# Phase-0 bf16 splitting moved from VectorE to GpSimd, and the router product moved from TensorE to VectorE in the FFN phase

A Trainium2 kernel in raw Bass, reviewed for correctness before it was run.

## The reference

~~~python
import numpy as np
import jax
import jax.numpy as jnp
def _softmax(x, axis=-1):
    return jax.nn.softmax(x, axis=axis)
def _gelu(x):
    return jax.nn.gelu(x, approximate=True)
def _silu(x):
    return jax.nn.silu(x)
def _sigmoid(x):
    return jax.nn.sigmoid(x)
def _layernorm(x, axis=-1, eps=1e-05):
    m = jnp.mean(x, axis=axis, keepdims=True)
    v = jnp.var(x, axis=axis, keepdims=True)
    return (x - m) / jnp.sqrt(v + eps)
def _scatter_add(tgt, idx, src, axis=0):
    return tgt.at[idx].add(src)
def _segment_sum(src, seg, n):
    return jax.ops.segment_sum(src, seg, n)
kernel_name = 'mk_gnn_ffn_d1_gnn_r8_8cf8da'
def setup_inputs(seed: int=0):
    np.random.seed(seed)
    _w = jnp.asarray
    def _rec_inputs():
        import jax
        import jax.numpy as jnp
        _gk = jax.random.key(seed)
        x = -0.0002117 + 1 * jax.random.normal(jax.random.fold_in(_gk, 1), (12500, 256), jnp.float32)
        src = jax.random.randint(jax.random.fold_in(_gk, 2), (200000,), 0, 12500, jnp.int32)
        dst = jnp.minimum((12500 * jax.random.uniform(jax.random.fold_in(_gk, 3), (200000,)) ** 2.0).astype(jnp.int32), 99999)
        _o = jnp.argsort(dst, stable=True)
        src = src[_o]
        dst = dst[_o]
        return (x, src, dst)
    x, src, dst = _rec_inputs()
    def _L0_gnn_setup():
        import jax, jax.numpy as jnp
        import numpy as np
        N_NODES = 12500
        N_EDGES = 200000
        D = 256
        def _sage_layer(x, src, dst, inv_deg, W_self, W_neigh, b):
            agg = jax.ops.segment_sum(x[src], dst, num_segments=N_NODES)
            mean = agg * inv_deg[:, None]
            return x @ W_self + mean @ W_neigh + b
        key = jax.random.key(seed)
        ks = jax.random.split(key, 16)
        inp = {'features': jax.random.normal(ks[0], (N_NODES, D), dtype=jnp.float32), 'src': jax.random.randint(ks[1], (N_EDGES,), 0, N_NODES, dtype=jnp.int32), 'dst': jax.random.randint(ks[2], (N_EDGES,), 0, N_NODES, dtype=jnp.int32)}
        scale = 1.0 / np.sqrt(D)
        for i in range(3):
            inp[f'W{i}_self'] = jax.random.normal(ks[3 + 4 * i], (D, D), dtype=jnp.float32) * scale
            inp[f'W{i}_neigh'] = jax.random.normal(ks[4 + 4 * i], (D, D), dtype=jnp.float32) * scale
            inp[f'b{i}'] = jnp.zeros((D,), dtype=jnp.float32)
        return inp
    _L0_gnn_all = _L0_gnn_setup()
    _L0_gnn_in = {k: v for k, v in _L0_gnn_all.items() if k in ('W0_self', 'W0_neigh', 'b0', 'W1_self', 'W1_neigh', 'b1', 'W2_self', 'W2_neigh', 'b2')}
    del _L0_gnn_all
    def _L0_ffn_setup():
        import jax, jax.numpy as jnp
        import numpy as np
        B, S, D = (8, 512, 256)
        H = 4 * D
        CAPACITY = 0.5
        key = jax.random.key(seed)
        ks = jax.random.split(key, 6)
        x = jax.random.normal(ks[0], (B, S, D), dtype=jnp.float32)
        attention_mask = jnp.zeros((B, 1, 1, S), dtype=jnp.float32)
        wr = jax.random.normal(ks[1], (D, 1), dtype=jnp.float32) * 0.02
        br = jnp.zeros((1,), dtype=jnp.float32)
        w1 = jax.random.normal(ks[2], (D, H), dtype=jnp.float32) * 0.02
        b1 = jnp.zeros((H,), dtype=jnp.float32)
        w2 = jax.random.normal(ks[3], (H, D), dtype=jnp.float32) * 0.02
        b2 = jnp.zeros((D,), dtype=jnp.float32)
        return {'x': x, 'attention_mask': attention_mask, 'wr': wr, 'br': br, 'w1': w1, 'b1': b1, 'w2': w2, 'b2': b2}
    _L0_ffn_all = _L0_ffn_setup()
    _L0_ffn_in = {k: v for k, v in _L0_ffn_all.items() if k in ('attention_mask', 'wr', 'br', 'w1', 'b1', 'w2', 'b2')}
    del _L0_ffn_all
    return {'x': x, 'src': src, 'dst': dst, 'L0_gnn_W0_self': _L0_gnn_in['W0_self'], 'L0_gnn_W0_neigh': _L0_gnn_in['W0_neigh'], 'L0_gnn_b0': _L0_gnn_in['b0'], 'L0_gnn_W1_self': _L0_gnn_in['W1_self'], 'L0_gnn_W1_neigh': _L0_gnn_in['W1_neigh'], 'L0_gnn_b1': _L0_gnn_in['b1'], 'L0_gnn_W2_self': _L0_gnn_in['W2_self'], 'L0_gnn_W2_neigh': _L0_gnn_in['W2_neigh'], 'L0_gnn_b2': _L0_gnn_in['b2'], 'L0_ffn_attention_mask': _L0_ffn_in['attention_mask'], 'L0_ffn_wr': _L0_ffn_in['wr'], 'L0_ffn_br': _L0_ffn_in['br'], 'L0_ffn_w1': _L0_ffn_in['w1'], 'L0_ffn_b1': _L0_ffn_in['b1'], 'L0_ffn_w2': _L0_ffn_in['w2'], 'L0_ffn_b2': _L0_ffn_in['b2']}
def reference(x, src, dst, L0_gnn_W0_self, L0_gnn_W0_neigh, L0_gnn_b0, L0_gnn_W1_self, L0_gnn_W1_neigh, L0_gnn_b1, L0_gnn_W2_self, L0_gnn_W2_neigh, L0_gnn_b2, L0_ffn_attention_mask, L0_ffn_wr, L0_ffn_br, L0_ffn_w1, L0_ffn_b1, L0_ffn_w2, L0_ffn_b2):
    import jax
    import jax.numpy as jnp
    def _L0_gnn_ref(features, src, dst, W0_self, W0_neigh, b0, W1_self, W1_neigh, b1, W2_self, W2_neigh, b2):
        import jax, jax.numpy as jnp
        import numpy as np
        N_NODES = 12500
        N_EDGES = 200000
        D = 256
        def _sage_layer(x, src, dst, inv_deg, W_self, W_neigh, b):
            agg = jax.ops.segment_sum(x[src], dst, num_segments=N_NODES)
            mean = agg * inv_deg[:, None]
            return x @ W_self + mean @ W_neigh + b
        deg = jax.ops.segment_sum(jnp.ones_like(src, dtype=features.dtype), dst, num_segments=N_NODES)
        inv_deg = 1.0 / jnp.maximum(deg, 1.0)
        h = _sage_layer(features, src, dst, inv_deg, W0_self, W0_neigh, b0)
        h = jax.nn.relu(h)
        h = _sage_layer(h, src, dst, inv_deg, W1_self, W1_neigh, b1)
        h = jax.nn.relu(h)
        h = _sage_layer(h, src, dst, inv_deg, W2_self, W2_neigh, b2)
        return h
    def _L0_ffn_ref(x, attention_mask, wr, br, w1, b1, w2, b2):
        import jax, jax.numpy as jnp
        import numpy as np
        B, S, D = (8, 512, 256)
        H = 4 * D
        CAPACITY = 0.5
        b, s, d = x.shape
        weights = (jnp.einsum('bsd,do->bso', x, wr) + br)[..., 0]
        k = max(1, int(CAPACITY * s))
        kk = k - 1 if k > 1 else 1
        _, idx = jax.lax.top_k(weights, k)
        sel_idx = idx[:, :kk]
        sel = jnp.take_along_axis(x, sel_idx[:, :, None], axis=1)
        h = jax.nn.gelu(jnp.einsum('bkd,dh->bkh', sel, w1) + b1)
        y = jnp.einsum('bkh,hd->bkd', h, w2) + b2
        w_sel = jnp.take_along_axis(weights, sel_idx, axis=1)
        y = y * w_sel[..., None]
        batch_idx = jnp.arange(b)[:, None]
        processed = jnp.zeros_like(x).at[batch_idx, sel_idx].set(y)
        return processed + x
    x = x + _L0_gnn_ref(_layernorm(x, axis=-1), src, dst, L0_gnn_W0_self, L0_gnn_W0_neigh, L0_gnn_b0, L0_gnn_W1_self, L0_gnn_W1_neigh, L0_gnn_b1, L0_gnn_W2_self, L0_gnn_W2_neigh, L0_gnn_b2)
    x = x + _L0_ffn_ref(_layernorm(x, axis=-1)[None], L0_ffn_attention_mask, L0_ffn_wr, L0_ffn_br, L0_ffn_w1, L0_ffn_b1, L0_ffn_w2, L0_ffn_b2)[0]
    return x
_drawn_inputs = setup_inputs
def setup_inputs(seed=0):
    import zlib
    import numpy as np
    out = dict(_drawn_inputs(seed))
    spreads = {'L0_gnn_b0': (0.0, 0.1),
     'L0_gnn_b1': (0.0, 0.1),
     'L0_gnn_b2': (0.0, 0.1),
     'L0_ffn_b1': (0.0, 0.8),
     'L0_ffn_b2': (0.0, 0.8)}
    factors = {'L0_ffn_wr': 3.464, 'L0_ffn_w1': 7.937, 'L0_ffn_w2': 7.428}
    for name, (base, spread) in spreads.items():
        noise = np.random.default_rng([zlib.crc32(name.encode()), seed]).standard_normal(out[name].shape)
        drawn = base * np.exp(spread * noise) if base else spread * noise
        out[name] = jnp.asarray(drawn.astype(out[name].dtype))
    for name, factor in factors.items():
        out[name] = (out[name] * factor).astype(out[name].dtype)
    return out
~~~

## The kernel before

This version passed the check below.

Parts that the change does not touch are left out, as marked.

~~~python
from contextlib import ExitStack
import numpy as np
import concourse.bass as bass
from concourse import mybir
ALU = mybir.AluOpType
ACT = mybir.ActivationFunctionType
AX = mybir.AxisListType
F32 = mybir.dt.float32
BF16 = mybir.dt.bfloat16
I32 = mybir.dt.int32
P = 128
PARTS = 3
GROUP = 4
RING = 16
RING_BLOCKS = RING // GROUP
LN_EPS = 1e-5
LAYERS = 3
PEEL = 6
LAST_LOOPED = 96
BATCH = 4
FIN_BUFS = 6
def gnn_ffn_program(nc, x, src, dst, w_self, w_neigh, b_gnn, wr, br, w1, b1, w2, b2, out):
    N, D = x.shape
    E = src.shape[0]
    H = w1.shape[1]
    KD, KH = D // P, H // P
    NT = -(-N // P)
    TAIL_ROWS = N - (NT - 1) * P
    TILES = -(-E // P)
    TAIL_EDGES = E - (TILES - 1) * P
    BLOCKS = -(-TILES // GROUP)
    TURN_TILES = 2 * RING
    PADDED = -(-TILES // TURN_TILES) * TURN_TILES
    PADDED_BLOCKS = PADDED // GROUP
    TURNS_PER_LAYER = PADDED // TURN_TILES
    PAIRS = BLOCKS + NT - 1
    CHUNKS = -(-PADDED // P)
    WHOLE = TILES // P
    SELECTED = max(1, N // 2) - 1
    DIGIT = 3
    TRIALS = 2 ** DIGIT - 1
    ROUNDS = (6, 6, 5)
    BATCHES = NT // BATCH + 1
    BLOCK_BITS = BLOCKS.bit_length()
# ... lines 45 to 50 left out
    table = [nc.dram_tensor(f"table{l}", (N, PARTS * D), BF16).ap() for l in range(LAYERS)]
    idx_dram = nc.dram_tensor("idx_dram", (P, PADDED + 2 * RING), I32).ap()
    yw_dram = nc.dram_tensor("yw_dram", (N, D), F32).ap()
    with ExitStack() as ctx:
        def sb(name, shape, dt=F32):
            return ctx.enter_context(nc.sbuf_tensor(name, shape, dt))
        def psum(name, shape):
            return ctx.enter_context(nc.psum_tensor(name, shape, F32))
        def sem(name):
            return ctx.enter_context(nc.semaphore(name))
        resid = sb("resid", [P, NT, D])
        gath = sb("gath", [P, RING, PARTS * D + 2], BF16)
        onehot = [sb(f"onehot{p}", [P, RING, P], BF16) for p in range(2)]
        dst_f = sb("dst_f", [P, GROUP * (2 ** BLOCK_BITS + 1)])
        idx_ring = sb("idx_ring", [P, 2, RING], I32)
        win_blocks = sb("win_blocks", [1, NT // 2], I32)
        w_gnn = sb("w_gnn", [P, KD, 2, 2 * D])
        w_gnn2 = sb("w_gnn2", [P, KD, 2 * D])
        w1_sb = w_gnn[:].rearrange("p k l n -> p k (l n)")
        w2_sb = sb("w2_sb", [P, KH, D])
        bias0 = sb("bias0", [P, KD])
        bias = sb("bias", [P, LAYERS - 1, D])
        b2_sb = sb("b2_sb", [P, D])
        b1_sb = sb("b1_sb", [P, KH])
        wr_sb = sb("wr_sb", [P, KD])
        br_sb = sb("br_sb", [P, 1])
        iota_row = sb("iota_row", [P, P])
        iota_col = sb("iota_col", [P, 1])
        window_ids = [sb(f"window_ids{p}", [P, P]) for p in range(2)]
        node_rev = sb("node_rev", [P, NT])
        window_base = sb("window_base", [P, NT])
        ident = sb("ident", [P, P])
        zeros = sb("zeros", [P, 2 * D], BF16)
        ones = sb("ones", [P, P])
        xb = [sb(f"xb{p}", [P, D]) for p in range(2)]
        feat = [sb(f"feat{p}", [P, D]) for p in range(2)]
        x1 = [sb(f"x1_{p}", [P, D]) for p in range(2)]
        featT = [sb(f"featT{p}", [P, KD, P]) for p in range(2)]
        split = [sb(f"split{p}", [P, PARTS, D], BF16) for p in range(2)]
        rest = sb("rest", [P, D])
        hidT = [sb(f"hidT{p}", [P, KH, P]) for p in range(2)]
        yw = [sb(f"yw{p}", [P, D]) for p in range(2)]
        stats4 = [sb(f"stats4_{p}", [P, BATCH, 6]) for p in range(2)]
# ... lines 94 to 119 left out
        FREE_WINDOWS = 48
        at = [FREE_WINDOWS * D]
        def scratch(cols, dt=F32):
            a = resid[:].rearrange("p n d -> p (n d)")[:, at[0]:at[0] + cols]
            at[0] += cols
# ... lines 125 to 185 left out
        base_ready = sem("base_ready")
        feat_ready = sem("feat_ready")
        tp_ready = sem("tp_ready")
        featT_ready = sem("featT_ready")
        mm_ready = sem("mm_ready")
        hi_ready = sem("hi_ready")
        rest_ready = sem("rest_ready")
        self_ready = sem("self_ready")
        mid_ready = sem("mid_ready")
        lo_ready = sem("lo_ready")
        stored = [sem(f"stored{p}") for p in range(2)]
        w1_loaded = sem("w1_loaded")
        f1_ready = sem("f1_ready")
        gelu_ready = sem("gelu_ready")
        y_ready = sem("y_ready")
        weight_ready = sem("weight_ready")
        ysum_ready = sem("ysum_ready")
        yw_ready = sem("yw_ready")
        yw_stored = [sem(f"yw_stored{p}") for p in range(2)]
        sel_step = sem("sel_step")
        part_ready = sem("part_ready")
        total_ready = sem("total_ready")
        fin_loaded = [sem(f"fin_loaded{k}") for k in range(FIN_BUFS)]
        fin_ready = sem("fin_ready")
        fin_stored = [sem(f"fin_stored{k}") for k in range(FIN_BUFS)]
        N_CONSTS = 10
        N_WEIGHTS = 16 * (2 * LAYERS + LAYERS + 5)
        def upto(phase, n):
            return n + ((phase - 1) * NT + 1)
        def turned(phase, n):
            return n + ((phase - 2) * NT + 1)
        def over_windows(eng, depth, slot):
            for w in range(PEEL):
# ... lines 219 to 224 left out
        def exists(n):
            return not isinstance(n, int) or 0 <= n < NT
        def earlier(half, p, delay):
            return half - (delay - p + 1) // 2
        def col(n):
            return bass.ds(n, 1) if not isinstance(n, int) else slice(n, n + 1)
        def window_rows(t, n):
# ... lines 232 to 242 left out
        TURNS = LAST_LOOPED // (FIN_BUFS * BATCH)
        def over_batches(eng, slot, first, last):
            if first == 0:
                for q in range(4):
# ... lines 247 to 252 left out
            if last > BATCHES // 4:
                for q in range(4):
                    slot(BATCHES // 4, q)
        def batch(turn, q, delay):
            b = turn * 4 + (q - delay)
            return None if isinstance(b, int) and not 0 <= b < BATCHES else b
        def batch_windows(b):
            n = b * BATCH
            return range(n, NT) if isinstance(b, int) and b == BATCHES - 1 else [n + i for i in range(BATCH)]
        def batch_turn(turn, q, delay, scale):
            return turn * scale + (scale if q >= delay else 0)
        def window_span(t, n):
# ... lines 265 to 267 left out
        def _(sp):
            def load_x(turn, q):
# ... lines 270 to 274 left out
                if isinstance(b, int) and b == BATCHES - 1:
                    sp.wait_ge(pad_ready, 1)
                    for k, n in enumerate(batch_windows(b)):
                        sp.wait_ge(x0_loaded[k], turn * 16)
                        sp.dma_start(resid[0:rows(n), n, :], window_rows(x, n)).then_inc(x0_loaded[k], 16)
                else:
                    sp.dma_start(resid[:, bass.ds(b * BATCH, BATCH), :], window_span(x, b * BATCH)
# ... lines 282 to 296 left out
                             dst[0:(BLOCKS - 1) * GROUP * P].rearrange("(b e) -> e b", e=GROUP * P)
                             [GROUP * P - 1:GROUP * P, :]).then_inc(last_loaded, 16)
            for l in range(LAYERS):
                w_l = w_gnn[:, :, l, :] if l < 2 else w_gnn2[:]
                for h, w in enumerate((w_neigh[l], w_self[l])):
                    sp.dma_start(w_l[:, :, h * D:(h + 1) * D],
                                 w.rearrange("(k p) n -> p k n", p=P)).then_inc(w_loaded, 16)
                if l:
                    sp.dma_start(bias[:, l - 1, :], b_gnn[l].partition_broadcast(P)).then_inc(w_loaded, 16)
            sp.dma_start(w2_sb[:], w2.rearrange("(k p) n -> p k n", p=P)).then_inc(w_loaded, 16)
            sp.dma_start(b2_sb[:], b2.partition_broadcast(P)).then_inc(w_loaded, 16)
            sp.dma_start(br_sb[:], br.partition_broadcast(P)).then_inc(w_loaded, 16)
            with nc.allow_non_contiguous_dma("small vectors onto the partitions"):
                sp.dma_start(b1_sb[:], b1.rearrange("(k p) -> p k", p=P)).then_inc(w_loaded, 16)
                sp.dma_start(bias0[:], b_gnn[0].rearrange("(k p) -> p k", p=P)).then_inc(w_loaded, 16)
                sp.dma_start(wr_sb[:], wr.rearrange("(k p) o -> p (k o)", p=P)).then_inc(w_loaded, 16)
            with sp.Fori(1, FREE_WINDOWS // (4 * BATCH)) as turn:
                for q in range(4):
                    load_x(turn, q)
            sp.wait_ge(steps_ready, 1)
            sp.dma_start(idx_dram[:, 0:PADDED], idx_all[:, 0:PADDED]).then_inc(idx_stored, 16)
            sp.dma_start(idx_dram[:, PADDED:PADDED + 2 * RING], idx_all[:, 0:2 * RING]).then_inc(idx_stored, 16)
            sp.wait_ge(idx_stored, 32)
            for h in range(2):
                sp.dma_start(idx_ring[:, h, :], idx_dram[:, h * RING:(h + 1) * RING]).then_inc(idx_loaded[h], 16)
            over_batches(sp, load_x, FREE_WINDOWS // (4 * BATCH), BATCHES)
            for layer in range(LAYERS):
                with sp.Fori(0, TURNS_PER_LAYER) as it:
                    for h in range(2):
                        for j in range(RING):
                            sp.wait_ge(landed[j], it * 32 + 16 * (2 * layer * TURNS_PER_LAYER + h + 1))
# ... lines 328 to 335 left out
            for p in range(2):
                sp.wait_ge(yw_stored[p], 16 * (FIN_BUFS * BATCH // 2))
            def load_batch(it, k):
                sp.dma_start(fin[k], window_span(yw_dram, it * (FIN_BUFS * BATCH) + k * BATCH)
# ... lines 340 to 344 left out
            with sp.Fori(1, TURNS) as it:
                for k in range(FIN_BUFS):
                    sp.wait_ge(fin_stored[k], it * 16)
                    load_batch(it, k)
            for p, n in enumerate(range(LAST_LOOPED, NT)):
                sp.wait_ge(fin_stored[p], 16 * TURNS)
                sp.dma_start(fin[p][0:rows(n), 0, :], window_rows(yw_dram, n)).then_inc(fin_loaded[p], 16)
        @block.gpsimd
        def _(pool):
            g = nc.gpsimd
            small = dict(allow_small_or_imprecise_dtypes=True)
            g.iota(iota_row[:], [[1, P]], base=0, channel_multiplier=0, **small).then_inc(consts, 1)
            g.iota(iota_col[:], [[1, 1]], base=0, channel_multiplier=1, **small).then_inc(consts, 1)
            g.iota(window_base[:], [[P, NT]], base=0, channel_multiplier=0, **small).then_inc(consts, 1)
            g.iota(node_rev[:], [[-P, NT]], base=N, channel_multiplier=-1, **small).then_inc(consts, 1)
            for layer in range(LAYERS):
                if layer:
                    for p in range(2):
                        pool.wait_ge(stored[p], 16 * (NT // 2) * layer)
                else:
                    for k in range(4):
                        pool.wait_ge(slots_stored[k], 16 * (1 + BATCHES // 4 + (k < 2)))
                with pool.Fori(0, TURNS_PER_LAYER) as it:
                    for h in range(2):
                        pool.wait_ge(idx_loaded[h], it * 16 + 16 * (layer * TURNS_PER_LAYER + 1))
                        for q in range(RING_BLOCKS):
                            pool.wait_ge(slots_free, it * (2 * RING_BLOCKS)
                                         + (layer * PADDED_BLOCKS + h * RING_BLOCKS + q + 1))
                            pool.sem_inc(pool_turn, 1)
                            for j in range(q * GROUP, (q + 1) * GROUP):
                                g.indirect_dma_start(gath[:, j, 0:PARTS * D], None, table[layer][:, :],
                                                     bass.IndirectOffsetOnAxis(ap=idx_ring[:, h, j:j + 1], axis=0)
                                                     ).then_inc(landed[j], 16)
        @block.tensor
        def _(pe):
# ... lines 380 to 389 left out
            for c in range(CHUNKS):
                for h in range(2):
                    pe.wait_ge(edge_T_copied, c * 2 + (h + 1))
                    nc.tensor.transpose(yb[h][:, 0:P], edge_f[:, h, c, :], ident[:]).then_inc(edge_T, 1)
            pe.wait_ge(w_loaded, N_WEIGHTS)
            pe.wait_ge(edge_T_copied, CHUNKS * 2 + 2)
            def transposes(phase, n, p):
# ... lines 397 to 402 left out
                for k in range(KD):
                    last = nc.tensor.transpose(tp[:, k, 0:r], feat[p][0:r, k * P:(k + 1) * P], ident[0:r, 0:r])
                last.then_inc(tp_ready, 1)
            def layer_product(phase, n, p):
                pe.wait_ge(featT_ready, upto(phase, n))
# ... lines 408 to 410 left out
                for k in range(KD):
                    w = w_gnn[:, k, phase, :] if phase < 2 else w_gnn2[:, k, :]
                    last = mm(yb[p][0:r, :], featT[p][:, k, 0:r], w, start=(k == 0), stop=(k == KD - 1))
                last.then_inc(mm_ready, 1)
            def transposes_z(n, p):
                pe.wait_ge(mean_ready, n + 1)
# ... lines 417 to 420 left out
                for k in range(KD):
                    for h, z in enumerate((feat[p], xb[p])):
                        last = nc.tensor.transpose(tp[:, h, k * P:k * P + r], z[0:r, k * P:(k + 1) * P],
                                                   ident[0:r, 0:r])
                last.then_inc(z_tp_ready, 1)
            def product0(n, p):
                pe.wait_ge(zT_ready, n + 1)
# ... lines 428 to 430 left out
                for m in range(KD):
                    for k in range(2 * KD):
                        h = k // KD
                        last = mm(hT[:, m, 0:r], w_gnn[:, k % KD, 0, h * D + m * P:h * D + (m + 1) * P],
                                  zT[p][:, k, 0:r], start=(k == 0), stop=(k == 2 * KD - 1))
                last.then_inc(hT_ready, 1)
            pe_blocks = pair_blocks(pe)
            def aggregate(layer, n, half, p):
# ... lines 439 to 494 left out
            def ffn_up(n, p):
                pe.wait_ge(featT_ready, upto(3, n))
                if not isinstance(n, int) or n:
                    pe.wait_ge(gelu_ready, n)
                r = rows(n)
                for j in range(KH):
                    for k in range(KD):
                        last = mm(hid[:, j // 4, (j % 4) * P:(j % 4) * P + r], w1_sb[:, k, j * P:(j + 1) * P],
                                  featT[p][:, k, 0:r], start=(k == 0), stop=(k == KD - 1))
                last.then_inc(f1_ready, 1)
            def ffn_down(n, p):
                pe.wait_ge(gelu_ready, n + 1)
                if not isinstance(n, int) or n:
                    pe.wait_ge(yw_ready, n)
                r = rows(n)
                for j in range(KH):
                    mm(y0[0:r, 0:D], hidT[p][:, j, 0:r], w2_sb[:, j, :], start=(j == 0), stop=(j == KH - 1))
                for k in range(KD):
                    last = mm(y0[0:r, D:D + 1], featT[p][:, k, 0:r], wr_sb[:, k:k + 1],
                              start=(k == 0), stop=(k == KD - 1))
                last.then_inc(y_ready, 1)
            pe.wait_ge(w1_loaded, 16)
            pe.wait_ge(lo_ready, upto(2, NT - 1))
            def slot_ffn(w, half, p):
                if exists(w - 2):
                    transposes(3, w - 2, p)
                if exists(w - 4):
                    ffn_down(w - 4, p)
                if exists(w - 3):
                    ffn_up(w - 3, 1 - p)
                if exists(w):
                    aggregate(2, w, half, p)
            over_windows(pe, 4, slot_ffn)
            with pe.Fori(0, sum(ROUNDS) + 2) as i:
                pe.wait_ge(part_ready, i + 1)
                mm(tp[:, 0, 0:TRIALS], ones[:], part[:], start=True, stop=True).then_inc(total_ready, 1)
        @block.vector
        def _(dve):
# ... lines 533 to 535 left out
            v.memset(eps[:], LN_EPS).then_inc(consts, 1)
            v.memset(gath[:, :, PARTS * D:PARTS * D + 2], 1.0).then_inc(consts, 1)
            v.memset(edge_i[:, 0, WHOLE:CHUNKS, :], 0).then_inc(consts, 1)
            v.memset(edge_i[:, 1, WHOLE:CHUNKS, :], N).then_inc(consts, 1)
            dve.wait_ge(consts, N_CONSTS)
            v.tensor_scalar(ident[:], iota_row[:], iota_col[:, 0:1], None, ALU.is_equal).then_inc(ident_ready, 1)
            def statistics(turn, q):
# ... lines 543 to 555 left out
                dve.sem_inc(dve_turn, 1)
                for i, n in enumerate(batch_windows(b)):
                    ins = v.bn_aggr(mv4[p][:, i, :], stats4[p][:, i, :])
                ins.then_inc(mv4_ready, 1)
            def normalise4(turn, q):
                b, p = batch(turn, q, 1), 1 - q % 2
                if b is None:
                    return
                done = turn * 4 + q
                dve.wait_ge(sd4_ready, done)
                cols = len(batch_windows(b))
                v.reciprocal(rstd4[p][:, 0:cols], sd4[p][:, 0:cols]).then_inc(rstd4_ready, 1)
                dve.wait_ge(rstd4_ready, done)
                for i, n in enumerate(batch_windows(b)):
                    ins = v.tensor_scalar(resid[:, col(n), :], resid[:, col(n), :], mv4[p][:, i, 0:1],
                                          rstd4[p][:, i:i + 1], ALU.subtract, ALU.mult)
                ins.then_inc(ln_ready, 1)
            def batch_tiles(b, q, delay):
                cols, k = len(batch_windows(b)), (q - delay) % 4
                return cols, resid[:, bass.ds(b * BATCH, cols), :], gath[:, k * BATCH:k * BATCH + cols, :]
            def first_rest(turn, q):
                b, p = batch(turn, q, 2), q % 2
                if b is None:
                    return
                cols, ln, parts = batch_tiles(b, q, 2)
                dve.wait_ge(hi4_ready, turn * 4 + (q - 1))
                if not isinstance(b, int) or b >= 2:
                    dve.wait_ge(lo4_ready, turn * 4 + (q - 3))
                v.tensor_tensor(rest4[p][:, 0:cols, :], ln, parts[:, :, 0:D], ALU.subtract).then_inc(rest4_ready, 1)
            def last_part(turn, q):
                b, p = batch(turn, q, 3), 1 - q % 2
                if b is None:
                    return
                cols, ln, parts = batch_tiles(b, q, 3)
                dve.wait_ge(mid4_ready, turn * 4 + (q - 2))
                v.tensor_tensor(parts[:, :, 2 * D:3 * D], rest4[p][:, 0:cols, :], parts[:, :, D:2 * D],
                                ALU.subtract).then_inc(lo4_ready, 1)
            def slot_phase0(turn, q):
                statistics(turn, q)
                first_rest(turn, q)
                last_part(turn, q)
                normalise4(turn, q)
            PREP_TURN = 1
            over_batches(dve, slot_phase0, 0, PREP_TURN)
            v.memset(win_block[0:1, 0, 0:1], 0).then_inc(prep, 1)
            dve.wait_ge(last_loaded, 16)
            v.tensor_scalar(last_win[0:1, 0:BLOCKS - 1], last_dst[0:1, 0:BLOCKS - 1], P.bit_length() - 1, None,
                            ALU.arith_shift_right).then_inc(prep, 1)
            dve.wait_ge(prep, 2)
            v.tensor_copy(last_winf[0:1, 0:BLOCKS - 1], last_win[0:1, 0:BLOCKS - 1]).then_inc(prep, 1)
            dve.wait_ge(bcast_ready, 1)
            v.tensor_scalar(before[:, 0:BLOCKS - 1], y0[:, 0:BLOCKS - 1], iota_col[:, 0:1], None,
                            ALU.is_le).then_inc(prep, 1)
            dve.wait_ge(prep, 4)
            v.tensor_reduce(win_cnt, before[:, 0:BLOCKS - 1], AX.X, ALU.add).then_inc(prep, 1)
            dve.wait_ge(ends_T, 1)
            v.tensor_copy(win_block[0:1, :, :].rearrange("p j t -> p (j t)")[:, 1:NT + 1], tp[0:1, 0, 0:NT]
# ... lines 613 to 617 left out
            with dve.Fori(0, CHUNKS) as c:
                at_c = dve.snap(c * P)
                dve.wait_ge(edge_T, c * 2 + 1)
                v.tensor_copy(idx_all[:, bass.ds(at_c, P)], yb[0][:, 0:P]).then_inc(edge_T_copied, 1)
                dve.wait_ge(edge_T, c * 2 + 2)
                v.tensor_copy(dst_f[:, bass.ds(at_c, P)], yb[1][:, 0:P]).then_inc(edge_T_copied, 1)
            dve.wait_ge(edge_T_copied, 2 * CHUNKS + 2)
            v.memset(weight[:], 0.0).then_inc(prep, 1)
            dve.wait_ge(prep, 9)
            half = NT // 2
# ... lines 628 to 638 left out
            dve.sem_inc(steps_ready, 1)
            v.memset(resid[:, LAST_LOOPED:NT, :], 0.0).then_inc(pad_ready, 1)
            dve.wait_ge(pad_ready, 1)
            over_batches(dve, slot_phase0, PREP_TURN, BATCHES)
            dve.wait_ge(w_loaded, N_WEIGHTS)
            dve.wait_ge(lo4_ready, BATCHES)
            def x_stats(phase, n, half, p, src_tile):
                v.bn_stats(stats[p][0:rows(n), :], src_tile).then_inc(stats_ready, 1)
# ... lines 647 to 649 left out
            def normalise(phase, n, p, src_tile):
# ... lines 651 to 656 left out
                v.tensor_scalar(feat[p][0:r, :], src_tile, mv[p][0:r, 0:1], rstd[p][0:r, 0:1],
                                ALU.subtract, ALU.mult).then_inc(feat_ready, 1)
            def split_product(phase, n, p):
                r = rows(n)
# ... lines 661 to 664 left out
                v.tensor_tensor(rest[0:r, :], yb[p][0:r, 0:D], split[p][0:r, 0, :],
                                ALU.subtract).then_inc(rest_ready, 1)
                v.tensor_tensor(resid[0:r, col(n), :], yb[p][0:r, D:2 * D], bias[0:r, phase - 1, :],
                                ALU.add).then_inc(self_ready, 1)
                dve.wait_ge(mid_ready, upto(phase, n))
                v.tensor_tensor(split[p][0:r, 2, :], rest[0:r, :], split[p][0:r, 1, :],
                                ALU.subtract).then_inc(lo_ready, 1)
            dve_blocks = pair_blocks(dve)
            def onehots(layer, n, half, p):
                first, shared = dve_blocks(half, p)
                v.tensor_scalar(window_ids[p][:], iota_row[:], window_base[:, col(n)], None,
                                ALU.add).then_inc(ids_ready, 1)
                dve.wait_ge(ids_ready, n + (layer * NT + 1))
                dve.sem_inc(dve_turn, 1)
# ... lines 679 to 687 left out
            def mean_done(n, p):
# ... lines 689 to 691 left out
                dve.wait_ge(deg_ready, n + 1)
                v.reciprocal(inv_deg[0:r, col(n)], deg[0:r, :]).then_inc(inv_ready, 1)
                dve.wait_ge(inv_ready, n + 1)
                if not isinstance(n, int) or n >= 2:
                    dve.wait_ge(z_tp_ready, n - 1)
                mean, inv = feat[p][0:r, :], inv_deg[0:r, col(n)]
                v.tensor_scalar(mean, agg_lo[p][0:r, 0:D], inv, None, ALU.mult).then_inc(lo_added, 1)
                dve.wait_ge(lo_added, n + 1)
                v.scalar_tensor_tensor(out=mean, in0=agg[p][0:r, 1, :], scalar=inv, in1=mean, op0=ALU.mult,
                                       op1=ALU.add).then_inc(mid_added, 1)
                dve.wait_ge(mid_added, n + 1)
                v.scalar_tensor_tensor(out=mean, in0=agg[p][0:r, 0, :], scalar=inv, in1=mean, op0=ALU.mult,
                                       op1=ALU.add).then_inc(mean_ready, 1)
            def aggregate_done(layer, n, p):
                r = rows(n)
                dve.wait_ge(agg_ready, n + (layer * NT + 1))
                total, inv = resid[0:r, col(n), :], inv_deg[0:r, col(n)]
                for sums, added in ((agg_lo[p][0:r, 0:D], lo_added), (agg[p][0:r, 1, :], mid_added)):
                    v.scalar_tensor_tensor(out=total, in0=sums, scalar=inv, in1=total, op0=ALU.mult,
                                           op1=ALU.add).then_inc(added, 1)
                    dve.wait_ge(added, n + (layer * NT + 1))
                o = feat[p] if layer < 2 else rest
# ... lines 714 to 727 left out
            over_windows(dve, 4, slot_layer0)
            dve.wait_ge(self_ready, NT)
            def slot_layer1(w, half, p):
                if exists(w):
                    onehots(1, w, half, p)
                if exists(w - 1):
                    aggregate_done(1, w - 1, 1 - p)
                if exists(w - 3):
                    split_product(2, w - 3, 1 - p)
            over_windows(dve, 3, slot_layer1)
            dve.wait_ge(self_ready, NT * 2)
            dve.wait_ge(lo_ready, NT * 2)
            def ffn_result(n, half, p):
                r = rows(n)
                dve.wait_ge(y_ready, n + 1)
                v.tensor_scalar(weight[0:r, col(n)], y0[0:r, D:D + 1], br_sb[0:r, 0:1], None,
                                ALU.add).then_inc(weight_ready, 1)
                if not isinstance(n, int) or n >= 2:
                    dve.wait_ge(yw_stored[p], half * 16)
                v.tensor_tensor(yw[p][0:r, :], y0[0:r, 0:D], b2_sb[0:r, :], ALU.add).then_inc(ysum_ready, 1)
                dve.wait_ge(weight_ready, n + 1)
                dve.wait_ge(ysum_ready, n + 1)
                v.tensor_scalar(yw[p][0:r, :], yw[p][0:r, :], weight[0:r, col(n)], None,
                                ALU.mult).then_inc(yw_ready, 1)
            def slot_ffn(w, half, p):
                if exists(w):
                    onehots(2, w, half, p)
                if exists(w - 1):
                    n, q = w - 1, 1 - p
                    r = rows(n)
                    if not isinstance(n, int) or n >= 2:
                        dve.wait_ge(base_ready, n - 1)
                    aggregate_done(2, n, q)
                    dve.wait_ge(x_loaded[q], earlier(half, p, 1) * 16 + 16)
                    dve.wait_ge(o_ready, n + 1)
                    v.tensor_tensor(x1[q][0:r, :], rest[0:r, :], xb[q][0:r, :], ALU.add).then_inc(x1_ready, 1)
                    dve.wait_ge(x1_ready, n + 1)
                    x_stats(3, n, half, q, x1[q][0:r, :])
                    normalise(3, n, q, x1[q][0:r, :])
                    dve.wait_ge(feat_ready, turned(3, n))
                    v.tensor_tensor(resid[0:r, col(n), :], x1[q][0:r, :], feat[q][0:r, :],
                                    ALU.add).then_inc(base_ready, 1)
                if exists(w - 4):
                    ffn_result(w - 4, earlier(half, p, 4), p)
            over_windows(dve, 4, slot_ffn)
            key, hi16, lo16 = (x1[0][:, 0:NT].bitcast(I32), x1[1][:, 0:NT].bitcast(I32), xb[0][:, 0:NT].bitcast(I32))
            low, cand = xb[1][:, 0:NT], feat[0][:, 0:NT]
            flag, exist = feat[1][:, 0:NT], rest[:, 0:NT]
            flags = hidT[0][:, 0:TRIALS, 0:NT]
            st = stats[0]
            thr, step, wanted, gain = (st[:, i:i + 1] for i in range(4))
            count = [0]
            def link(ins, base=0):
                count[0] += 1
                ins.then_inc(sel_step, 1)
                dve.wait_ge(sel_step, base + count[0])
            dve.wait_ge(weight_ready, NT)
            dve.wait_ge(yw_ready, NT)
            dve.wait_ge(base_ready, NT)
            bits = weight[:].bitcast(I32)
            link(v.tensor_scalar(key, bits, 31, 0x7FFFFFFF, ALU.arith_shift_right, ALU.bitwise_and))
            link(v.tensor_tensor(key, key, bits, ALU.bitwise_xor))
# ... lines 790 to 800 left out
            def total_of(done):
                v.tensor_reduce(part[:, 0:1], flag, AX.X, ALU.add).then_inc(part_ready, 1)
                dve.wait_ge(total_ready, done + 1)
            def search(rounds):
# ... lines 805 to 807 left out
                PER_ROUND = 6
                with dve.Fori(0, rounds) as i:
# ... lines 810 to 812 left out
                    link(v.tensor_tensor(flags, cand.unsqueeze(1).to_broadcast([P, TRIALS, NT]),
                                         trial[:].unsqueeze(2).to_broadcast([P, TRIALS, NT]), ALU.is_ge), base)
                    v.tensor_reduce(part[:], flags, AX.X, ALU.add).then_inc(part_ready, 1)
                    dve.wait_ge(total_ready, i + (done + 1))
                    link(v.tensor_scalar(gains[:], tp[:, 0, 0:TRIALS], wanted, step, ALU.is_ge, ALU.mult), base)
# ... lines 818 to 841 left out
            def add_batch(it, k):
                for b in range(BATCH):
                    n = it * (FIN_BUFS * BATCH) + (k * BATCH + b)
                    last = v.scalar_tensor_tensor(out=fin[k][:, b, :], in0=fin[k][:, b, :], scalar=sel[:, col(n)],
                                                  in1=resid[:, col(n), :], op0=ALU.mult, op1=ALU.add)
                last.then_inc(fin_ready, 1)
            with dve.Fori(0, TURNS) as it:
                for k in range(FIN_BUFS):
                    dve.wait_ge(fin_loaded[k], it * 16 + 16)
                    add_batch(it, k)
            for p, n in enumerate(range(LAST_LOOPED, NT)):
                r = rows(n)
                dve.wait_ge(fin_loaded[p], 16 * (TURNS + 1))
                v.scalar_tensor_tensor(out=fin[p][0:r, 0, :], in0=fin[p][0:r, 0, :], scalar=sel[0:r, n:n + 1],
                                       in1=resid[0:r, n, :], op0=ALU.mult, op1=ALU.add).then_inc(fin_ready, 1)
        @block.scalar
        def _(act):
# ... lines 859 to 864 left out
            def copy_transposed(phase, n, p):
# ... lines 866 to 873 left out
                func = ACT.Relu if phase == 2 else ACT.Copy
                a.activation(featT[p][:, :, 0:r], tp[:, :, 0:r], func).then_inc(featT_ready, 1)
            def split_store(phase, n, half, p):
                r = rows(n)
# ... lines 878 to 881 left out
                act.wait_ge(rest_ready, upto(phase, n))
                a.copy(split[p][0:r, 1, :], rest[0:r, :]).then_inc(mid_ready, 1)
                act.wait_ge(mid_ready, upto(phase, n))
                act.wait_ge(lo_ready, upto(phase, n))
                act.dma_start(window_rows(table[phase], n),
                              split[p][0:r, :, :].rearrange("p t d -> p (t d)")).then_inc(stored[p], 16)
            def slot_phase0(turn, q):
                b, p = batch(turn, q, 0), q % 2
                if b is not None:
# ... lines 891 to 895 left out
                if b is not None:
                    cols, k = len(batch_windows(b)), (q - 2) % 4
                    act.wait_ge(rest4_ready, turn * 4 + (q - 1))
                    a.copy(gath[:, k * BATCH:k * BATCH + cols, D:2 * D], rest4[p][:, 0:cols, :]
                           ).then_inc(mid4_ready, 1)
                b = batch(turn, q, 1)
                if b is not None:
# ... lines 903 to 905 left out
                    a.copy(gath[:, k * BATCH:k * BATCH + cols, 0:D], resid[:, bass.ds(b * BATCH, cols), :]
                           ).then_inc(hi4_ready, 1)
                b = batch(turn, q, 3)
                if b is not None:
                    k = (q - 3) % 4
                    act.wait_ge(mid4_ready, turn * 4 + (q - 2))
                    act.wait_ge(lo4_ready, turn * 4 + (q - 2))
                    if isinstance(b, int) and b == BATCHES - 1:
                        for i, n in enumerate(batch_windows(b)):
# ... lines 915 to 921 left out
            over_batches(act, slot_phase0, 0, BATCHES)
            act.wait_ge(w_loaded, N_WEIGHTS)
            def slot_layer0(w, half, p):
                if exists(w - 1):
# ... lines 926 to 937 left out
                if exists(w - 3):
# ... lines 939 to 942 left out
                    for m in range(KD):
                        last = a.activation(featT[1 - p][:, m, 0:r], hT[:, m, 0:r], ACT.Relu,
                                            bias=bias0[:, m:m + 1])
                    last.then_inc(featT_ready, 1)
                if exists(w - 4):
                    split_store(1, w - 4, earlier(half, p, 4), p)
# ... lines 949 to 957 left out
            def gelu(n, p):
# ... lines 959 to 962 left out
                for j in range(KH):
                    last = a.activation(hidT[p][:, j, 0:r], hid[:, j // 4, (j % 4) * P:(j % 4) * P + r],
                                        ACT.Gelu_apprx_tanh, bias=b1_sb[:, j:j + 1])
                last.then_inc(gelu_ready, 1)
            act.wait_ge(feat_ready, turned(2, NT - 1))
            def slot_ffn(w, half, p):
# ... lines 969 to 992 left out
def kernel(x, src, dst, L0_gnn_W0_self, L0_gnn_W0_neigh, L0_gnn_b0, L0_gnn_W1_self, L0_gnn_W1_neigh, L0_gnn_b1,
# ... lines 994 to 999 left out
    def give(name, a):
        a = np.ascontiguousarray(a)
        arrays[name] = a
        return nc.dram_tensor(name, a.shape, mybir.dt.from_np(a.dtype), kind="ExternalInput").ap()
    out = nc.dram_tensor("out", x.shape, F32, kind="ExternalOutput").ap()
# ... lines 1005 to 1014 left out
~~~

## The change

The change rebalances engines. GpSimd is idle until the gathers start, so it takes over the two subtractions that split the normalised input into three bf16 parts, leaving VectorE with statistics and normalisation. In the FFN phase the one-column router matmuls leave TensorE: VectorE multiplies the normalised row by a broadcast `wr_sb` and reduces it into `weight`, and `ffn_result` then adds the bias. Two new semaphores order the reuse of `rest` and the reduction.

~~~diff
--- before.py
+++ after.py
@@ -71,9 +71,9 @@
         bias0 = sb("bias0", [P, KD])
         bias = sb("bias", [P, LAYERS - 1, D])
         b2_sb = sb("b2_sb", [P, D])
         b1_sb = sb("b1_sb", [P, KH])
-        wr_sb = sb("wr_sb", [P, KD])
+        wr_sb = sb("wr_sb", [P, D])
         br_sb = sb("br_sb", [P, 1])
         iota_row = sb("iota_row", [P, P])
         iota_col = sb("iota_col", [P, 1])
         window_ids = [sb(f"window_ids{p}", [P, P]) for p in range(2)]
@@ -197,8 +197,10 @@
         w1_loaded = sem("w1_loaded")
         f1_ready = sem("f1_ready")
         gelu_ready = sem("gelu_ready")
         y_ready = sem("y_ready")
+        routed_ready = sem("routed_ready")
+        route_ready = sem("route_ready")
         weight_ready = sem("weight_ready")
         ysum_ready = sem("ysum_ready")
         yw_ready = sem("yw_ready")
         yw_stored = [sem(f"yw_stored{p}") for p in range(2)]
@@ -308,9 +310,9 @@
             sp.dma_start(br_sb[:], br.partition_broadcast(P)).then_inc(w_loaded, 16)
             with nc.allow_non_contiguous_dma("small vectors onto the partitions"):
                 sp.dma_start(b1_sb[:], b1.rearrange("(k p) -> p k", p=P)).then_inc(w_loaded, 16)
                 sp.dma_start(bias0[:], b_gnn[0].rearrange("(k p) -> p k", p=P)).then_inc(w_loaded, 16)
-                sp.dma_start(wr_sb[:], wr.rearrange("(k p) o -> p (k o)", p=P)).then_inc(w_loaded, 16)
+            sp.dma_start(wr_sb[:], wr.rearrange("k o -> (k o)").partition_broadcast(P)).then_inc(w_loaded, 16)
             with sp.Fori(1, FREE_WINDOWS // (4 * BATCH)) as turn:
                 for q in range(4):
                     load_x(turn, q)
             sp.wait_ge(steps_ready, 1)
@@ -356,8 +358,32 @@
             g.iota(iota_row[:], [[1, P]], base=0, channel_multiplier=0, **small).then_inc(consts, 1)
             g.iota(iota_col[:], [[1, 1]], base=0, channel_multiplier=1, **small).then_inc(consts, 1)
             g.iota(window_base[:], [[P, NT]], base=0, channel_multiplier=0, **small).then_inc(consts, 1)
             g.iota(node_rev[:], [[-P, NT]], base=N, channel_multiplier=-1, **small).then_inc(consts, 1)
+            def batch_tiles(b, q, delay):
+                cols, k = len(batch_windows(b)), (q - delay) % 4
+                return cols, resid[:, bass.ds(b * BATCH, cols), :], gath[:, k * BATCH:k * BATCH + cols, :]
+            def first_rest(turn, q):
+                b, p = batch(turn, q, 2), q % 2
+                if b is None:
+                    return
+                cols, ln, parts = batch_tiles(b, q, 2)
+                pool.wait_ge(hi4_ready, turn * 4 + (q - 1))
+                if not isinstance(b, int) or b >= 2:
+                    pool.wait_ge(lo4_ready, turn * 4 + (q - 3))
+                g.tensor_tensor(rest4[p][:, 0:cols, :], ln, parts[:, :, 0:D], ALU.subtract).then_inc(rest4_ready, 1)
+            def last_part(turn, q):
+                b, p = batch(turn, q, 3), 1 - q % 2
+                if b is None:
+                    return
+                cols, ln, parts = batch_tiles(b, q, 3)
+                pool.wait_ge(mid4_ready, turn * 4 + (q - 2))
+                g.tensor_tensor(parts[:, :, 2 * D:3 * D], rest4[p][:, 0:cols, :], parts[:, :, D:2 * D],
+                                ALU.subtract).then_inc(lo4_ready, 1)
+            def slot_phase0(turn, q):
+                first_rest(turn, q)
+                last_part(turn, q)
+            over_batches(pool, slot_phase0, 0, BATCHES)
             for layer in range(LAYERS):
                 if layer:
                     for p in range(2):
                         pool.wait_ge(stored[p], 16 * (NT // 2) * layer)
@@ -507,12 +533,9 @@
                 if not isinstance(n, int) or n:
                     pe.wait_ge(yw_ready, n)
                 r = rows(n)
                 for j in range(KH):
-                    mm(y0[0:r, 0:D], hidT[p][:, j, 0:r], w2_sb[:, j, :], start=(j == 0), stop=(j == KH - 1))
-                for k in range(KD):
-                    last = mm(y0[0:r, D:D + 1], featT[p][:, k, 0:r], wr_sb[:, k:k + 1],
-                              start=(k == 0), stop=(k == KD - 1))
+                    last = mm(y0[0:r, 0:D], hidT[p][:, j, 0:r], w2_sb[:, j, :], start=(j == 0), stop=(j == KH - 1))
                 last.then_inc(y_ready, 1)
             pe.wait_ge(w1_loaded, 16)
             pe.wait_ge(lo_ready, upto(2, NT - 1))
             def slot_ffn(w, half, p):
@@ -569,32 +592,10 @@
                 for i, n in enumerate(batch_windows(b)):
                     ins = v.tensor_scalar(resid[:, col(n), :], resid[:, col(n), :], mv4[p][:, i, 0:1],
                                           rstd4[p][:, i:i + 1], ALU.subtract, ALU.mult)
                 ins.then_inc(ln_ready, 1)
-            def batch_tiles(b, q, delay):
-                cols, k = len(batch_windows(b)), (q - delay) % 4
-                return cols, resid[:, bass.ds(b * BATCH, cols), :], gath[:, k * BATCH:k * BATCH + cols, :]
-            def first_rest(turn, q):
-                b, p = batch(turn, q, 2), q % 2
-                if b is None:
-                    return
-                cols, ln, parts = batch_tiles(b, q, 2)
-                dve.wait_ge(hi4_ready, turn * 4 + (q - 1))
-                if not isinstance(b, int) or b >= 2:
-                    dve.wait_ge(lo4_ready, turn * 4 + (q - 3))
-                v.tensor_tensor(rest4[p][:, 0:cols, :], ln, parts[:, :, 0:D], ALU.subtract).then_inc(rest4_ready, 1)
-            def last_part(turn, q):
-                b, p = batch(turn, q, 3), 1 - q % 2
-                if b is None:
-                    return
-                cols, ln, parts = batch_tiles(b, q, 3)
-                dve.wait_ge(mid4_ready, turn * 4 + (q - 2))
-                v.tensor_tensor(parts[:, :, 2 * D:3 * D], rest4[p][:, 0:cols, :], parts[:, :, D:2 * D],
-                                ALU.subtract).then_inc(lo4_ready, 1)
             def slot_phase0(turn, q):
                 statistics(turn, q)
-                first_rest(turn, q)
-                last_part(turn, q)
                 normalise4(turn, q)
             PREP_TURN = 1
             over_batches(dve, slot_phase0, 0, PREP_TURN)
             v.memset(win_block[0:1, 0, 0:1], 0).then_inc(prep, 1)
@@ -739,9 +740,9 @@
             dve.wait_ge(lo_ready, NT * 2)
             def ffn_result(n, half, p):
                 r = rows(n)
                 dve.wait_ge(y_ready, n + 1)
-                v.tensor_scalar(weight[0:r, col(n)], y0[0:r, D:D + 1], br_sb[0:r, 0:1], None,
+                v.tensor_scalar(weight[0:r, col(n)], weight[0:r, col(n)], br_sb[0:r, 0:1], None,
                                 ALU.add).then_inc(weight_ready, 1)
                 if not isinstance(n, int) or n >= 2:
                     dve.wait_ge(yw_stored[p], half * 16)
                 v.tensor_tensor(yw[p][0:r, :], y0[0:r, 0:D], b2_sb[0:r, :], ALU.add).then_inc(ysum_ready, 1)
@@ -754,8 +755,10 @@
                     onehots(2, w, half, p)
                 if exists(w - 1):
                     n, q = w - 1, 1 - p
                     r = rows(n)
+                    if not isinstance(n, int) or n:
+                        dve.wait_ge(route_ready, n)
                     if not isinstance(n, int) or n >= 2:
                         dve.wait_ge(base_ready, n - 1)
                     aggregate_done(2, n, q)
                     dve.wait_ge(x_loaded[q], earlier(half, p, 1) * 16 + 16)
@@ -764,10 +767,13 @@
                     dve.wait_ge(x1_ready, n + 1)
                     x_stats(3, n, half, q, x1[q][0:r, :])
                     normalise(3, n, q, x1[q][0:r, :])
                     dve.wait_ge(feat_ready, turned(3, n))
+                    v.tensor_tensor(rest[0:r, :], feat[q][0:r, :], wr_sb[0:r, :], ALU.mult).then_inc(routed_ready, 1)
                     v.tensor_tensor(resid[0:r, col(n), :], x1[q][0:r, :], feat[q][0:r, :],
                                     ALU.add).then_inc(base_ready, 1)
+                    dve.wait_ge(routed_ready, n + 1)
+                    v.tensor_reduce(weight[0:r, col(n)], rest[0:r, :], AX.X, ALU.add).then_inc(route_ready, 1)
                 if exists(w - 4):
                     ffn_result(w - 4, earlier(half, p, 4), p)
             over_windows(dve, 4, slot_ffn)
             key, hi16, lo16 = (x1[0][:, 0:NT].bitcast(I32), x1[1][:, 0:NT].bitcast(I32), xb[0][:, 0:NT].bitcast(I32))
~~~

## The check

The check is the build for the chip, then a run in the instruction-level simulator with its race detector on. The run must end, and the outputs must be finite and agree with the reference within bounds. The ways it can end:

A. it passes
B. a data race: two accesses to the same memory (SBUF, PSUM or DRAM) that nothing orders, a PSUM bank conflict among them
C. a semaphore race: a wait that different increments can meet, or an increment or clear that is not ordered with a wait and can change what the wait sees
D. deadlock or hang: instructions wait on each other for ever, whether the build finds the cycle, the simulator stops, or the run times out
E. NaN or inf turns up in an output or on the way
F. wrong values: finite, but they differ from the reference by more than the check allows
G. a read of memory that was never written or still holds another tile's data, or an access out of bounds
H. the build refuses the kernel: no space, an operand or instruction that the hardware rules do not allow, or a check of the builder such as low-precision accumulation
I. the chip stops the program with an error

## The review, before the run

Sizes: NT = 98, BATCHES = 25, the last window has 84 rows, and phase 0 runs slots s = 0..27.

**GpSimd phase 0, counts.** `first_rest` handles batch s-2 and waits `hi4_ready` ≥ s-1, which is batches 0..s-2. `last_part` handles batch s-3 and waits `mid4_ready` ≥ s-2. Turn 6 reaches batches 22, 23, 24 in `first_rest` and 21..24 in `last_part`. So `rest4_ready` and `lo4_ready` both end at 25, matching `dve.wait_ge(lo4_ready, BATCHES)`. VectorE no longer increments either one, so each has a single incrementing engine.

**Cycles.** The ScalarE hi copy in slot s-1 feeds GpSimd `first_rest` in slot s. That feeds the ScalarE mid copy in slot s, then GpSimd `last_part` in slot s+1. VectorE waits directly on none of this inside the phase-0 loop; through `sd4_ready` it waits only for ScalarE's earlier slots of it. Its preparation needs only the iotas from GpSimd, which are issued first. No cycle.

**`rest4`.** The rewrite for batch b waits `lo4_ready` ≥ b-1, so `last_part(b-2)` is complete. That instruction itself waited for ScalarE's mid copy of b-2. Both readers are covered.

**`gath`.** The low part goes into slot b%4 only after `hi4_ready` and `mid4_ready`. This is the chain VectorE used before for the slot's previous store. The gathers wait on all four `slots_stored`, which come after `lo4_ready`. The `1.0` columns are disjoint.

**`resid`.** GpSimd reads it after the hi copy. VectorE first overwrites it for layer 0 after the `lo4_ready` wait. Scratch windows from 48 on are reached only through `ln_ready`, hence after loading.

**What VectorE lost.** The `hi4_ready` and `mid4_ready` waits are gone from its loop. `mv4` and `rstd4` reuse is still held by `dve.wait_ge(sd4_ready, done)`, `dve.wait_ge(rstd4_ready, done)` and `dve.wait_ge(ln_ready, turn * 4 + (q - 1))`.

**Operands.** Both GpSimd instructions touch SBUF only, never PSUM. fp32 minus bf16 uses the ordinary fp32 path. `bass.ds` with a loop register and register-valued waits are already used on other engines.

**`rest` in the FFN phase.** The aggregate output is read by the `x1` add, and `x1_ready` is waited before the product overwrites it. The reduce follows `dve.wait_ge(routed_ready, n + 1)`. The next window's write follows `dve.wait_ge(route_ready, n)`, with n earlier increments available. ScalarE's last reads of `rest` in layer 1 are behind `lo_ready` ≥ 2·NT.

**`weight`, the place deserving least trust.** `ffn_result` has no direct wait on `route_ready`. For ordinary windows, the window w-1 branch of the same slot waits `route_ready` ≥ w-1, beyond the required w-3. The last window is reduced in slot 98 and read in slot 101 with no later `route_ready` wait. However, `ffn_result(94)` runs after that reduce in slot 98 and waits on `weight_ready` from a later VectorE instruction. In-order completion therefore covers the reduce. The kernel already depends on this where only the last instruction of a group increments, as in `ins.then_inc(ln_ready, 1)`.

**TensorE.** `last` is now the final `w2_sb` matmul, so `y_ready` still marks a complete `y0[0:r, 0:D]`. Removing the second accumulation group in that bank removes a `has_written` concern. `featT` has one fewer reader.

**Loads and space.** `wr_sb` is still one DMA, so the 14 counted in `N_WEIGHTS` hold. `"k o -> (k o)"` of a (256, 1) tensor is contiguous, and the broadcast matches that of `b2`. It costs 1016 more bytes per partition. The visible buffers total about 193 KB against the roughly 208 KiB the Trainium skill's SBUF page gives as usable. The hidden allocations leave a small doubt.

**Numerics.** A 256-term fp32 sum errs around 1e-6. Router values spread around 1.1, so neighbours at the median lie about 2e-4 apart. A swapped row there carries a weight near zero. Rows 84..127 of the last column keep the earlier `memset` zero.

Chances: A 0.84, B 0.05, C 0.01, D 0.02, E 0.01, F 0.02, G 0.01, H 0.03, I 0.01.

Forecast: A

## The result

The version passed the check.

## Which parts matter

Each of these was run through the same check:

- the change without its part at lines 360 to 360 (from `for layer in range(LAYERS):`) of the kernel before: deadlocked ("DeadlockException: Deadlock detected! / simulate(): machine quiescent with 7 timeline(s) still parked — deadlock: /   core 0 I-1060: parked on SemWait { wait: SyncWait { sync_type: semaphore, id: 136, ant_name: Some("onehot_ready"), wait_mode: sem_ge_reg, wait_value: None, wait_reg: Some("PE_tmp_1057") }, receive_overhead_ns: 12 }")
- the change without its part at lines 511 to 596 (from `mm(y0[0:r, 0:D], hidT[p][:, j, 0:r], w2_sb[:, j, :], start=(j == 0), s`) of the kernel before: failed with a data race ("RaceCondition: Single-core race (core 0) / WRITE(hidT0) without proper synchronization with prior op WRITE(hidT0) which is Pool instruction #10, but this WRITE is only synchronized with Pool instructions through #9. / Prior Instruction I-532 :  PL TensorTensor wait:S[hi4_ready]>=1 out=[dt.float32@hidT0_set:[[1024, 128], [1, 1024]]] in=[dt.float32@resid_set:[[25088, 128], [1, 1024]], dt.bfloat16@gath_set:[[12320, 128], [770, 4], [1, 256]]] op=AluOpType.subtract  update:S[rest4_ready]++1")

## Why

**Single producer for the two phase-0 counts.** In this version GpSimd alone increments `rest4_ready` and `lo4_ready`, once per batch in `first_rest` and once in `last_part`. Over slots 0..27 that gives 25 of each, which meets `dve.wait_ge(lo4_ready, BATCHES)`. The two partial runs break this from either side.

Without the GpSimd block, no visible instruction increments either semaphore.
- ScalarE's phase-0 loop then stops at `act.wait_ge(rest4_ready, turn * 4 + (q - 1))`.
- VectorE stands at `dve.wait_ge(lo4_ready, BATCHES)` at the latest. That line is ahead of its layer-0 windows, where `onehots` is called.
- TensorE's waits on one-hots belong to the aggregation, and VectorE's later windows build the one-hots (the increment of `onehot_ready` is among the lines left out).

So TensorE waits for VectorE, and VectorE, directly or through ScalarE, for a GpSimd count that never comes. That fits the one wait printed, on `onehot_ready`; the other six parked timelines are not shown.

With lines 511 to 596 left as they were, VectorE keeps its own copies of the two helpers. Both engines then write `rest4`. The tool reports two writes of `hidT0`. The prior one is a Pool `TensorTensor` with `wait:S[hi4_ready]>=1`. That wait value belongs to turn 0, q = 2, which is batch 0's `first_rest`. The other writer is not named; VectorE's duplicate `first_rest` is the likely one. Moving the helpers without deleting the originals is therefore a race.

**`rest4` shares storage with `hidT`.** The printed output operand, `hidT0_set`, shows this for `rest4[0]`: 4 × 256 elements equal 8 × 128. GpSimd's phase-0 writes must therefore be finished before `gelu` writes `hidT`.
- ScalarE's own phase-0 loop orders this. At slot 27 it waits `act.wait_ge(lo4_ready, turn * 4 + (q - 2))`, with value 25.
- By then all 25 `last_part` instructions are done. Each of them waited, through `mid4_ready`, for its `first_rest`.

**Reuse of `rest4` inside phase 0.** In slot s, `first_rest` writes for batch s-2 after `pool.wait_ge(lo4_ready, turn * 4 + (q - 3))`. That means batches 0..s-4 are finished, and s-4 was the previous user of that half. A threshold one smaller would drop that explicit order (not run).

**`rest` in the FFN phase.** The product overwrites it after `dve.wait_ge(x1_ready, n + 1)`. The reduce follows `dve.wait_ge(routed_ready, n + 1)`. The next window is held by `dve.wait_ge(route_ready, n)`, for which windows 0..n-1 supply exactly n increments.

**`weight`.** `ffn_result` has no wait of its own on `route_ready`.
- In slots up to 98, the wait in the w-1 branch covers column w-4.
- Slot 98 waits for 97, so columns 95 and 96 are covered too.
- Column 97 is reduced in slot 98 and read in slot 101. Only VectorE's in-order completion covers it, through waits on later VectorE instructions such as those on `weight_ready`. The full run accepted this with the race detector on.

**TensorE and the load.** `last` is now the final `w2_sb` product, so `y_ready` still marks complete data in `y0[0:r, 0:D]`. `wr_sb` remains one DMA, so the 14 in `N_WEIGHTS` hold.

**Not settled.** No printed run isolates the router's move to VectorE. The second partial run restored the old TensorE lines along with the VectorE helpers, and it stopped at the race. Whether either new semaphore is strictly needed was not run. The size of the output error is not shown.

## On a chip

Column 97 of `weight` relies on VectorE finishing its instructions in order, which fits the Trainium skill's VectorE and TensorE pages (strict FIFO queue; one intervening VectorE instruction removed the measured stale read), but no chip run is shown. By the skill's SBUF page, GpSimd instructions that read SBUF contend over the shared ports with VectorE instructions that have two SBUF inputs or run in a 2-port perf mode. That costs time rather than correctness, and no timing is shown.

## The review in hindsight

The forecast was right. The deciding step was counting `rest4_ready` and `lo4_ready` to 25 and seeing that "each has a single incrementing engine". The two partial runs confirm it: with no producer the kernel deadlocks, and with a second one it races. The walk through `weight`, down to column 97 being covered only by in-order completion, named a read that no direct wait covers and closed it with specific slots.

One thing was missing: the review treated `rest4` as a buffer of its own and closed it with its phase-0 readers. The tool message shows that it lies in `hidT`, so the handoff to `gelu` also needed ordering. The declaration is left out, so the review could not read this directly. The ScalarE wait that closes it, `act.wait_ge(lo4_ready, turn * 4 + (q - 2))`, was visible.

## What to carry to other kernels

When work moves from one engine to another, check that the old copy is deleted and that every semaphore the work increments still has its intended producers and the same total. In the partial runs here, a missing producer deadlocked the kernel, and a duplicate one was a data race. Place the moved loop in the new engine's program ahead of anything that waits, even indirectly, for its results. Find the real storage behind each scratch view too, because a buffer that looks private can lie in one that a later phase writes.
